# A change to a kernel

A Trainium2 kernel in Tile. Each change is traced through the code before it is run; then its result is given, and at the end why.

## The inputs

From the reference program:

~~~python
kernel_name = 'mk_conv_attn_hybrid_d4_conv_nchw256_a631f3'
~~~

The reference program's inputs, by name, type and shape:

~~~text
x: float32 [2, 256, 32, 32]
L0_conv_Wq: float32 [256, 256]
L0_conv_bq: float32 [256]
L0_conv_Wk: float32 [256, 256]
L0_conv_bk: float32 [256]
L0_conv_Wv: float32 [256, 256]
L0_conv_bv: float32 [256]
L0_conv_Wo: float32 [256, 256]
L0_conv_bo: float32 [256]
L1_conv_gn_w: float32 [256]
L1_conv_gn_b: float32 [256]
L1_conv_w_in: float32 [1536, 256]
L1_conv_w_out: float32 [256, 512]
L1_conv_b_out: float32 [256]
L2_attn_w_qkv: float32 [768, 256]
L2_attn_b_qkv: float32 [768]
L2_attn_rel_pos: float32 [8, 127]
L2_attn_w_out: float32 [256, 256]
L2_attn_b_out: float32 [256]
L2_ffn_Wr: float32 [256, 8]
L2_ffn_br: float32 [8]
L2_ffn_ln_g: float32 [8, 256]
L2_ffn_ln_b: float32 [8, 256]
L2_ffn_W1: float32 [8, 256, 1024]
L2_ffn_b1: float32 [8, 1024]
L2_ffn_W2: float32 [8, 1024, 256]
L2_ffn_b2: float32 [8, 256]
L3_attn_Wt: float32 [256, 32]
L3_attn_Wx: float32 [256, 32]
L3_attn_bh: float32 [32]
L3_attn_Wa: float32 [32, 1]
L3_attn_ba: float32 [1]
L3_ffn_gate_w: float32 [256, 8]
L3_ffn_gate_b: float32 [8]
L3_ffn_W1: float32 [8, 256, 512]
L3_ffn_b1: float32 [8, 512]
L3_ffn_W2: float32 [8, 512, 256]
L3_ffn_b2: float32 [8, 256]
~~~

## The kernel

This version passes the check below. Parts that the changes do not touch are left out, as marked.

~~~python
from contextlib import ExitStack
import numpy as np
import concourse.bacc as bacc
import concourse.bass as bass
import concourse.tile as tile
from concourse import mybir
from concourse._compat import with_exitstack
from concourse.bass_utils import run_bass_kernel_spmd
from concourse.masks import make_identity
F32 = mybir.dt.float32
I32 = mybir.dt.int32
U32 = mybir.dt.uint32
# ... lines 13 to 16 left out
P = 128
B, C, N = 2, 256, 1024
T = B * N
NT = T // P
CC = C // P
CH = 512
NCH = T // CH
WIN = 64
SHIFT = WIN // 2
E = 8
IT = N // P
TILE = 128
GROUPS = {
    (2, 0): range(0, IT), (2, 1): range(IT, NT),
    (3, 0): range(0, IT), (3, 1): range(IT, IT + IT // 2), (3, 2): range(IT + IT // 2, NT),
}
BACK = (2, 1), (3, 1)
FOLLOWS = {(2, 1), (3, 1), (3, 2)}
SLOT_TILES = {IT: 2 * N // TILE + E - 1, IT // 2: N // TILE + E - 1}
NTILES = SLOT_TILES[IT]
LANES = 3
# ... lines 38 to 47 stand in the diff
    def __init__(self, ctx, tc, ins, out):
        self.tc, self.nc, self.ins, self.out = tc, tc.nc, ins, out
        nc = self.nc
        self.const = ctx.enter_context(tc.tile_pool(name="const", bufs=1))
        self.small = ctx.enter_context(tc.tile_pool(name="small", bufs=4))
        self.ident = self.const.tile([P, P], F32, name="ident")
        make_identity(nc, self.ident)
    def load(self, pool, name, view=None, shape=None, engine=None, **kw):
        src = self.ins[name]
        if view is not None:
            src = src.rearrange(view, **kw)
        t = pool.tile(list(shape or src.shape), F32, name=f"sb_{name}")
        (engine or self.nc.sync).dma_start(out=t, in_=src)
        return t
    def load_row(self, pool, name):
        src = self.ins[name]
        t = pool.tile([P, src.shape[0]], F32, name=f"sb_{name}")
        self.nc.scalar.dma_start(out=t, in_=src.partition_broadcast(P))
        return t
    def rsqrt(self, var, eps):
        nc = self.nc
        n = var.shape[1]
# ... lines 70 to 75 left out
    def shared_attention(self, qT, kT, v, v_odd, ctx, done):
        tc, nc = self.tc, self.nc
        S, G, B, LATE = 32, P // 32, N // 32, 8
        DIRECT = (B - LATE) * S
# ... lines 80 to 83 left out
        sb = ctx.enter_context(tc.tile_pool(name="sa_sb", bufs=2))
# ... lines 85 to 87 left out
        names = "least got shift total parts scores weights late sums rec norm"
        least, got, shift, total, parts, scores, weights, late, sums, rec, norm = ({} for _ in names.split())
# ... lines 90 to 114 left out
        def reduce(m):
            h = m % 2
            nc.vector.tensor_reduce(least[m // 2][:, 1, h : h + 1], scores[m][1], AX.X, ALU.min)
            if h == 1:
                got[m // 2] = gather(least.pop(m // 2), 2, "sa_got")
        def spread_least(k):
            t = self.small.tile([S, 2], F32, name="sa_min")
            nc.vector.tensor_reduce(t, got.pop(k), AX.X, ALU.min)
            shift[k] = self.small.tile([P, 2], F32, name="sa_shift")
            for c in range(G):
                nc.sync.dma_start(out=shift[k][S * c : S * (c + 1)], in_=t)
        def weigh(m):
# ... lines 127 to 129 left out
            for r in range(2):
                nc.scalar.activation(
                    scores[m][r], scores[m][r], AF.Exp, bias=shift[m // 2][:, r : r + 1], scale=-1.0,
# ... lines 133 to 151 left out
        def value(m):
# ... lines 153 to 155 left out
            for t in range(B // 4):
                for k in range(2):
                    b = B // 2 * k + B // 4 * j + t
                    at = B * h + b
                    if b < B - LATE:
# ... lines 161 to 166 left out
                    nc.tensor.matmul(
                        sums[i][64 * k : 64 * (k + 1)], lhsT=values, rhs=w,
                        start=(h == 0 and j == 0 and t == 0), stop=(h == 1 and j == 1 and t == B // 4 - 1),
                    )
        def invert(i):
# ... lines 172 to 175 left out
            shape = [S, 4, S]
            nc.gpsimd.tensor_tensor(
                rec[i], self.ident[0:S, 0:S].unsqueeze(1).to_broadcast(shape), broadcast(r, shape), ALU.mult
# ... lines 179 to 212 left out
    def layer0(self, xT):
        tc, nc = self.tc, self.nc
        with ExitStack() as ctx:
# ... lines 216 to 219 left out
            v = big.tile([P, NT, C], F32, name="v")
# ... lines 221 to 223 left out
            ) as psum:
# ... lines 225 to 227 left out
                wo = w.tile([P, 4, C], F32, name="sb_wo")
# ... lines 229 to 243 left out
                st = xp.tile([P, CC * B, 2, 6], F32, name="gn_st")
                mv = xp.tile([P, CC * B, 2], F32, name="gn_mv")
                for c in range(CC):
                    for b in range(B):
                        for k in range(2):
                            at = b * N + k * CH
                            nc.vector.bn_stats(st[:, c * B + b, k, :], xT[:, c, at : at + CH])
                        nc.vector.bn_aggr(mv[:, c * B + b, :], st[:, c * B + b])
# ... lines 252 to 255 left out
                for c in range(CC):
                    for b in range(B):
                        j = c * B + b
# ... lines 259 to 262 left out
                for weight, to in ((wk, kT), (wq, qT)):
                    for o in range(CC):
                        for t in range(NCH):
# ... lines 266 to 273 left out
                            if to is qT:
# ... lines 275 to 287 left out
                for i in range(NT):
                    ps = psum.tile([P, C], F32, name="ps_v", tag="ps_row")
# ... lines 290 to 300 left out
                for t in range(8):
                    ps = psum.tile([P, C], F32, name="ps_v", tag="ps_row")
# ... lines 303 to 309 left out
            zero = big.tile([P, C], F32, name="zero")
            nc.gpsimd.memset(zero, 0.0)
            for slots in self.slots_in:
                for m in range(NTILES):
                    nc.gpsimd.dma_start(out=slots[m * P : (m + 1) * P, :], in_=zero)
            outs = {}
            oT = ctx.enter_context(tc.tile_pool(name="l0_oT", bufs=1))
            def done(i, sums, norm, psum):
                per = C // 32
                t, at = i // per, (i % per) * 32
                if at == 0:
                    outs[t] = oT.tile([P, 4, C], F32, name="oT")
                nc.vector.tensor_tensor(outs[t][:, :, at : at + 32], sums, norm, ALU.mult)
                if at + 32 < C:
                    return
                for o in range(CC):
                    ps = psum.tile([P, C], F32, name="ps_out", tag="ps_t")
# ... lines 327 to 331 left out
                    x = xT[:, o, t * C : (t + 1) * C]
                    nc.vector.scalar_tensor_tensor(x, ps, bo[:, o : o + 1], x, ALU.add, ALU.add)
            self.shared_attention(qT, kT, v, v_odd, ctx, done)
    def pool_stats(self, pool, psum, mv, average, tag="ps_row"):
        nc = self.nc
        n = mv.shape[1]
        out = []
        d = pool.tile([P, n], F32, name="gs_d")
        for step in range(2):
            ps = psum.tile([P, n], F32, name="ps_gs", tag=tag)
            average(ps, mv[:, :, 0] if step == 0 else d)
            got = pool.tile([P, n], F32, name=f"gs_{step}")
            nc.vector.tensor_copy(got, ps)
            out.append(got)
            if step == 0:
                nc.vector.tensor_tensor(d, mv[:, :, 0], got, ALU.subtract)
# ... lines 348 to 356 left out
    def layer1(self, xT, t, mv_t):
        tc, nc = self.tc, self.nc
        HID, S, H, QB = 512, 32, 4, 256
        BLOCKS, SLOTS = N // S, 2 * B * N // 64
        with ExitStack() as ctx:
            w = ctx.enter_context(tc.tile_pool(name="l1_w", bufs=1))
            sb = ctx.enter_context(tc.tile_pool(name="l1_sb", bufs=2))
# ... lines 364 to 368 left out
            nc.gpsimd.memset(whole, 1.0 / C)
# ... lines 370 to 375 left out
            st = w.tile([P, CC * B, 2, 6], F32, name="gn_st")
            mv = w.tile([P, CC * B, 2], F32, name="gn_mv")
            for c in range(CC):
                for b in range(B):
                    for k in range(2):
                        at = b * N + k * CH
                        nc.vector.bn_stats(st[:, c * B + b, k, :], xT[:, c, at : at + CH])
                    nc.vector.bn_aggr(mv[:, c * B + b, :], st[:, c * B + b])
            def average(ps, rows):
                for o in range(CC):
                    for c in range(CC):
                        nc.tensor.matmul(
                            ps[:, o * B : (o + 1) * B], lhsT=whole, rhs=rows[:, c * B : (c + 1) * B],
# ... lines 389 to 392 left out
            shift = w.tile([P, CC * B], F32, name="gn_shift")
            by_image = lambda a: a.rearrange("p (c b) -> p c b", b=B)
            channel = lambda a: broadcast(a, [P, CC, B])
            nc.vector.tensor_tensor(by_image(scale), by_image(scale), channel(gn_w), ALU.mult)
            nc.vector.tensor_tensor(shift, mean, scale, ALU.mult)
            nc.vector.tensor_tensor(by_image(shift), channel(gn_b), by_image(shift), ALU.subtract)
            xn, v, oT, q, k = {}, {}, {}, {}, {}
            def image(b, engine):
                xn[b] = sb.tile([P, CC, N], F32, name="xn", bufs=1)
                for c in range(CC):
                    j = c * B + b
                    to, x = xn[b][:, c, :], xT[:, c, b * N : (b + 1) * N]
                    by, plus = scale[:, j : j + 1], shift[:, j : j + 1]
                    if engine is nc.vector:
                        engine.tensor_scalar(to, x, by, plus, ALU.mult, ALU.add)
                    else:
                        engine.activation(to, x, AF.Identity, bias=plus, scale=by)
            def swap(to):
                for r in range(2):
                    nc.sync.dma_start(out=to[64 * r : 64 * r + 64, 1], in_=to[64 - 64 * r : 128 - 64 * r, 0])
            def keys(b, quad, p, half):
                def job(ps):
# ... lines 415 to 417 left out
                    to = k[b, quad][:, :, p, cols]
# ... lines 419 to 423 left out
                    def take():
                        nc.scalar.copy(to[:, 0], ps)
                        swap(to)
                    return take
                return job
            def queries(b, quad, n):
                def job(ps):
                    to = q[b, quad, n] = sb.tile([P, 2, 2, QB], F32, name="qh", bufs=3)
# ... lines 432 to 439 left out
                    def take():
                        nc.scalar.activation(to[:, 0], ps, AF.Copy, scale=-0.125)
                        swap(to)
# ... lines 443 to 463 left out
            def output(m):
                def job(ps):
# ... lines 466 to 473 left out
                    def take():
                        for o in range(CC):
                            at = b * N + n * QB
                            to = xT[:, o, at : at + QB]
                            pairs = ((to[:, P:], ps[:, o, :P]), (to[:, :P], ps[:, o, P:])) if crossed(m) else (
                                (to, ps[:, o]),
# ... lines 480 to 490 left out
            scores, least, total, shares, spread, sums = {}, {}, {}, {}, {}, {}
# ... lines 492 to 524 left out
            def invert(m):
                rec = self.small.tile([P, 8], F32, name="l1_rec")
                nc.vector.reciprocal(rec, total.pop(m))
                shares[m] = sb.tile([P, 8, S], F32, name="shares")
                shape = [P, 8, S]
                nc.gpsimd.tensor_tensor(
                    shares[m], eye.unsqueeze(1).to_broadcast(shape), broadcast(rec, shape), ALU.mult
                )
            def value(m, k):
                b, quad = m // 8, m // 4 % 2
                if k == 0:
                    sums[m] = banks("ps_o")
                    x = shares.pop(m).rearrange("p n q -> p (n q)")
# ... lines 538 to 540 left out
                x, steps = ring[:, lo : hi + 1 : hi - lo], BLOCKS // 4
                for t in range(steps * k, steps * (k + 1)):
# ... lines 543 to 563 left out
            def tokens(b, n):
                def job(ps):
# ... lines 566 to 571 left out
                    to = t[:, first : first + 2, :].rearrange("p i (c d) -> p i c d", c=CC)
                    ready.extend((first, first + 1))
                    return lambda: nc.scalar.copy(to, ps)
                return job
            def stats():
                i, st = ready.pop(0), self.small.tile([P, 6], F32, name="tok_st")
                nc.vector.bn_stats(st, t[:, i, :])
                nc.vector.bn_aggr(mv_t[:, i, :], st)
            K, Q, V, O, X = keys, queries, values, output, tokens
# ... lines 581 to 598 left out
            ready = []
            image(0, nc.vector)
            with tc.manual_schedule():
# ... lines 602 to 605 left out
                for n in range(SLOTS + 6):
# ... lines 607 to 643 left out
                    if n > SHARE and ready:
                        stats()
                while ready:
                    stats()
    def window_attention(self, t, late):
        tc, nc = self.tc, self.nc
        H, D = 8, 32
        with ExitStack() as ctx:
            w = ctx.enter_context(tc.tile_pool(name="wa_w", bufs=1))
            sb = ctx.enter_context(tc.tile_pool(name="wa_sb", bufs=2))
            psum = lambda name, bufs: ctx.enter_context(tc.tile_pool(name=name, bufs=bufs, space=PSUM))
            p_mm, p_s, p_av = psum("wa_mm", 3), psum("wa_s", 1), psum("wa_av", 1)
            late.misc = lambda shape, name: p_mm.tile(shape, F32, name=name, tag="ps_mm")
# ... lines 657 to 661 left out
            turned = w.tile([P, H, WIN], F32, name="turned")
            bias = w.tile([P, H, WIN], F32, name="bias")
            last = w.tile([P, H, WIN], F32, name="last")
            for r in range(2):
                nc.sync.dma_start(
                    out=turned[WIN * r : WIN * (r + 1)],
                    in_=bass.AP(rel.tensor, rel.offset, [[1, WIN], [2 * WIN - 1, H], [1, WIN]]),
                )
            for o in range(CC):
                nc.vector.tensor_copy(bias[:, o::CC, :], turned[:, 4 * o : 4 * o + 4, ::-1])
# ... lines 672 to 679 left out
            def normed(b):
                u = w.tile([P, IT, C], F32, name="u")
# ... lines 682 to 690 left out
                for half in range(2):
                    for c in range(CC):
                        ps = late.misc([P, 4, P], "ps_tr")
                        for j in range(4):
                            nc.tensor.transpose(ps[:, j, :], u[:, 4 * half + j, c * P : (c + 1) * P], self.ident)
                        to = uT[b][:, c, half * CH : (half + 1) * CH].rearrange("p (k t) -> p k t", t=P)
                        (nc.scalar.copy if c else nc.vector.tensor_copy)(to, ps)
                        yield
            def project(g, part):
# ... lines 700 to 702 left out
                ps = late.misc([P, CH], "ps_qk")
# ... lines 704 to 708 left out
                to = (q if part < CC else k)[g][:, part % CC, :]
                if part < CC:
                    nc.scalar.activation(to, ps, AF.Identity, bias=b_qk[:, part : part + 1])
                else:
                    nc.vector.tensor_scalar(to, ps, b_qk[:, part : part + 1], None, ALU.add)
# ... lines 714 to 742 left out
            def value(i):
                x = uT[i // IT][:, :, i % IT * P : (i % IT + 1) * P]
                v[i] = sb.tile([P, C], F32, name="va", bufs=4)
                ps = late.misc([P, C], "ps_va")
                for c in range(CC):
                    nc.tensor.matmul(
                        ps, lhsT=x[:, c, :], rhs=w_qkv[:, c, 2 * C :], start=(c == 0), stop=(c == CC - 1)
                    )
                nc.vector.tensor_tensor(v[i], ps, b_v, ALU.add)
            def turn(i):
                pT[i] = sb.tile([P, H, P], F32, name="ptT")
                for half in range(2):
                    ps = late.misc([P, H // 2, P], "ps_pt")
# ... lines 756 to 771 left out
            def output(i):
                x = o.pop(i)
                ps = late.misc([P, C], "ps_wo")
# ... lines 775 to 778 left out
                y = sb.tile([P, C], F32, name="y")
# ... lines 780 to 783 left out
            route, other = late.dispatch(2, 0), normed(1)
# ... lines 785 to 806 left out
    def run(self):
        tc, nc, ins = self.tc, self.nc, self.ins
        with ExitStack() as ctx:
            dram = ctx.enter_context(tc.tile_pool(name="slots", bufs=1, space=bass.MemoryType.DRAM))
            self.slots_in, self.slots_out = (
                [dram.tile([NTILES * TILE, C], F32, name=f"slots_{n}{b}") for b in range(B)] for n in ("in", "out")
            )
            with tc.tile_pool(name="xT", bufs=1, side="right") as xp:
                xT = xp.tile([P, CC, T], F32, name="xT")
                for b in range(B):
# ... lines 817 to 822 left out
                t = tok.tile([P, NT, C], F32, name="t")
# ... lines 824 to 826 left out
            late.run(self.window_attention(t, late))
class Late:
    def __init__(self, ctx, stack, t):
# ... lines 830 to 832 left out
        self.w = ctx.enter_context(tc.tile_pool(name="late_w", bufs=1))
        self.early = ctx.enter_context(tc.tile_pool(name="early_sb", bufs=2))
        self.made = {}
        self.u, self.uT, self.logits, self.routes, self.affine, self.kT, self.qb = ({} for _ in range(7))
        tl = lambda name, shape: self.w.tile(shape, F32, name=name)
        self.wr = {l: stack.load(self.w, n, "(c p) e -> p c e", p=P) for l, n in ((2, "wr"), (3, "gate_w"))}
        self.br = {l: stack.load_row(self.w, n) for l, n in ((2, "br"), (3, "gate_b"))}
        self.b2 = {l: stack.load(self.w, f"l{l}_b2") for l in (2, 3)}
        self.ln = stack.load(self.w, "l2_ln")
        iota = lambda t, pattern, base, step: nc.gpsimd.iota(
            t, pattern=pattern, base=base, channel_multiplier=step, allow_small_or_imprecise_dtypes=True
        )
        self.rank, self.number, self.limits = (tl(n, [P, E]) for n in ("rank", "number", "limits"))
        iota(self.number, [[1, E]], 0, 0)
        self.part = tl("part", [P, 1])
        iota(self.rank, [[-1, E]], E, 0)
        iota(self.limits, [[TILE, IT]], 0, 0)
        self.tiles = {}
        for key, tokens in GROUPS.items():
# ... lines 852 to 860 stand in the diff
        nc.gpsimd.memset(self.ones, 1.0)
        nc.gpsimd.affine_select(
            self.before, self.ones, pattern=[[1, P]], compare_op=ALU.is_ge, fill=0.0, base=-1, channel_multiplier=-1
        )
        U, R = 32, 4
        self.proj = {}
        for n in ("wt", "wx"):
            self.proj[n] = self.w.tile([P, CC, R, U], F32, name=f"sb_{n}")
            for r in range(R):
                nc.sync.dma_start(
                    out=self.proj[n][:, :, r, :], in_=self.ins[n].rearrange("(c p) u -> p c u", p=P)
                )
        self.bh, wa = (tl(f"sb_{n}", [P, 1]) for n in ("bh", "wa"))
        for r in range(R):
            for n, to in (("bh", self.bh), ("wa", wa)):
                nc.sync.dma_start(out=to[r * U : (r + 1) * U, :], in_=self.ins[n])
        self.ba = stack.load_row(self.w, "ba")
        G = U // R
        self.pick = tl("pick", [P, G, U])
# ... lines 880 to 886 left out
    def inverse_root(self, var, eps):
        nc, n = self.nc, var.shape[1]
        tl = lambda name, dt=F32: self.early.tile([P, n], dt, name=name)
        x, half, a = tl("ir_x"), tl("ir_half", I32), tl("ir_a")
        y = tl("ir_y", I32)
# ... lines 892 to 900 left out
    def norm(self, dst, src, tiles):
        nc, n = self.nc, len(tiles)
        st, mv = (self.early.tile([P, n, k], F32, name=f"n_{m}{n}") for k, m in ((6, "st"), (2, "mv")))
        for k, i in enumerate(tiles):
# ... lines 905 to 907 left out
        self.scale(dst, src, tiles, mv)
        yield 5.0
    def scale(self, dst, src, tiles, mv):
        nc = self.nc
        rs = self.inverse_root(mv[:, :, 1], 1e-5)
        for k, i in enumerate(tiles):
# ... lines 914 to 916 left out
    def channels(self, key, tiles):
        nc = self.nc
        self.uT[key] = self.early.tile([P, CC, CH], F32, name="uT")
        for c in range(CC):
            ps = self.misc([P, 4, P], "ps_tr")
            for k, i in enumerate(tiles):
                nc.tensor.transpose(ps[:, k, :], self.u[key][:, i, c * P : (c + 1) * P], self.ident)
            nc.vector.tensor_copy(self.uT[key][:, c, :].rearrange("p (k t) -> p k t", t=P), ps)
    def normed(self, key, tokens, half):
        tiles = range(4 * half, 4 * half + 4)
        if half == 0:
            self.u_of(key, len(tokens))
        yield from self.norm(
            lambda i: self.u[key][:, i, :], lambda i: self.t[:, tokens[i], :], tiles
        )
        self.channels(key, tiles)
        yield 4.0
    def u_of(self, key, n):
        self.u[key] = self.early.tile([P, IT, C], F32, name="u", bufs=3)[:, :n, :]
    def gate(self, l, b, half):
        nc, key = self.nc, (l, b)
# ... lines 938 to 940 left out
        shape, lg = [P, 4, E], self.logits[key][:, 4 * half : 4 * half + 4, :]
        ps = self.misc(shape, "ps_router")
# ... lines 943 to 948 left out
        nc.vector.tensor_tensor(lg, ps, self.br[l].unsqueeze(1).to_broadcast(shape), ALU.add)
        yield 3.0
    def dispatch(self, *key, done=0):
        l, b = key
        tokens = GROUPS[key]
        n = len(tokens)
        for half in range(done, n // 4):
            yield from self.gate(l, b, half)
        yield from self.route(key, n)
        u = self.u[key]
        if l == 2:
            yield from self.norm(lambda i: u[:, i, :], lambda i: u[:, i, :], range(n))
        p, shares, slots, rows = self.routes[key]
        nc = self.nc
        before = []
        for i in range(n):
            for slot in slots:
                ins = nc.gpsimd.indirect_dma_start(
                    out=self.stack.slots_in[b % 2],
                    out_offset=bass.IndirectOffsetOnAxis(ap=slot[:, i : i + 1], axis=0),
                    in_=u[:, i, :], in_offset=None,
                ).ins
                for other in before:
                    self.tc.declare_no_dep(ins, other, reason="a slot takes one token")
                before.append(ins)
            yield None if l == 2 else 0.5
        if l == 2:
            yield from self.shift(*key)
    def shift(self, *key):
        nc, t, l, tokens, p = self.nc, self.t, key[0], GROUPS[key], self.routes[key][0]
        for first in range(0, len(tokens), 4):
            ps = self.misc([E, 4, P], "ps_wT")
            for k in range(4):
                nc.tensor.transpose(ps[:, k, :], p[:, first + k, :], self.ident)
            wT = self.early.tile([E, 4, P], F32, name="wT", bufs=1)
            nc.vector.tensor_copy(wT, ps)
            yield
            yield
            for k in range(0, 4, 2):
                ps = self.misc([P, 2, C], "ps_b2")
                for r in range(2):
                    nc.tensor.matmul(ps[:, r, :], lhsT=wT[:, k + r, :], rhs=self.b2[l], start=True, stop=True)
                at = tokens[first + k]
                nc.vector.tensor_tensor(t[:, at : at + 2, :], t[:, at : at + 2, :], ps, ALU.add)
                yield
    def route(self, key, count):
        nc, l, lg = self.nc, key[0], self.logits[key]
        shape, slot_tiles = [P, count, E], SLOT_TILES[count]
        tl = lambda name, s=shape, dt=F32, bufs=1: self.early.tile(s, dt, name=name, bufs=bufs)
# ... lines 998 to 1004 stand in the diff
        yield soon
        yield soon
        nc.scalar.activation(lg, lg, AF.Exp)
        yield soon
        nc.vector.tensor_reduce(one, lg, AX.X, ALU.add)
        nc.vector.reciprocal(one, one)
        nc.vector.tensor_tensor(p, lg, broadcast(one, shape), ALU.mult)
        left = p
        for hot in (h0, h1):
            nc.vector.tensor_reduce(one, left, AX.X, ALU.max)
            nc.vector.tensor_tensor(eq, left, broadcast(one, shape), ALU.is_equal)
            nc.vector.tensor_tensor(eq, eq, over_tokens(self.rank), ALU.mult)
            nc.vector.tensor_reduce(one, eq, AX.X, ALU.max)
            nc.vector.tensor_tensor(hot, over_tokens(self.rank), broadcast(one, shape), ALU.is_equal)
            if hot is h0:
                nc.vector.scalar_tensor_tensor(lg, hot, -2.0, p, ALU.mult, ALU.add)
                left = lg
            yield None if l == 2 else 2.5
# ... lines 1023 to 1025 left out
        inside, counts = tl("rt_inside"), tl("rt_counts")
        for to, ones in ((inside, self.before), (counts, self.ones)):
            ps = self.misc(shape, "ps_counts")
            nc.tensor.matmul(flat(ps), lhsT=ones, rhs=flat(both), start=True, stop=True)
            nc.vector.tensor_copy(to, ps)
        yield soon
        a, k, n = tl("rt_a"), tl("rt_b"), 1
        nc.vector.tensor_copy(a, counts)
        while n < count:
            nc.vector.tensor_copy(k[:, :n], a[:, :n])
            nc.vector.tensor_tensor(k[:, n:], a[:, n:], a[:, : count - n], ALU.add)
            a, k, n = k, a, 2 * n
        total = a[:, count - 1, :]
        over, need = tl("rt_over", [P, E, count]), tl("rt_need", [P, E])
        nc.vector.tensor_tensor(
            over, broadcast(total, [P, E, count]), over_tokens(self.limits[:, :count], [P, E, count]), ALU.is_gt
        )
        nc.vector.tensor_reduce(need, over, AX.X, ALU.add)
        yield soon
        ends, spare, n = tl("rt_ends", [P, E]), tl("rt_spare", [P, E]), 1
        nc.vector.tensor_copy(ends, need)
        while n < E:
            nc.vector.tensor_copy(spare[:, :n], ends[:, :n])
            nc.vector.tensor_tensor(spare[:, n:], ends[:, n:], ends[:, : E - n], ALU.add)
            ends, spare, n = spare, ends, 2 * n
        nc.vector.tensor_tensor(spare, ends, need, ALU.subtract)
        nc.vector.tensor_scalar(spare, spare, float(TILE), None, ALU.mult)
        nc.vector.tensor_tensor(k, a, counts, ALU.subtract)
        nc.vector.tensor_tensor(k, k, inside, ALU.add)
        nc.vector.tensor_tensor(k, k, over_tokens(spare), ALU.add)
        slots, shares = [], []
# ... lines 1057 to 1063 stand in the diff
        whose, index = tl("rt_whose", shape_t), tl("rt_index", [P, slot_tiles])
        nc.vector.tensor_tensor(whose, over_tokens(ends, shape_t), broadcast(self.tiles[slot_tiles, key in BACK][:, :slot_tiles], shape_t), ALU.is_le)
        nc.vector.tensor_reduce(index, whose, AX.X, ALU.add)
        nc.vector.tensor_scalar(index, index, float(E - 1), None, ALU.min)
        if l == 2:
            nc.vector.tensor_tensor(
                whose, over_tokens(self.number, shape_t), broadcast(index, shape_t), ALU.is_equal
            )
        same, latest = tl("rt_same", [P, slot_tiles]), self.latest[l]
        nc.vector.tensor_tensor(
            same[:, LANES:], index[:, LANES:], index[:, : slot_tiles - LANES], ALU.is_equal
        )
        if key in FOLLOWS:
# ... lines 1077 to 1083 stand in the diff
        nc.vector.scalar_tensor_tensor(index, same, float(E * P), index, ALU.mult, ALU.add)
        rows = tl("rt_rows", [P, slot_tiles], U32, 2)
        nc.vector.tensor_copy(rows, index)
        yield soon
        if l == 2:
            picked = tl("rt_picked", shape_t)
            self.affine[key] = tl("rt_affine", [P, 2 * CC, slot_tiles], F32, 2)
            table = self.ln.rearrange("p a c e -> p (a c) e")
            for n in range(2 * CC):
                nc.vector.tensor_tensor(picked, whose, over_tokens(table[:, n, :], shape_t), ALU.mult)
                nc.vector.tensor_reduce(self.affine[key][:, n, :], picked, AX.X, ALU.add)
                yield
        nc.vector.tensor_tensor(p, p, both, ALU.mult)
        if l == 2:
            nc.vector.tensor_reduce(one, p, AX.X, ALU.add)
            nc.vector.reciprocal(one, one)
# ... lines 1100 to 1106 stand in the diff
    def experts(self, *key):
        nc, sb, (l, b) = self.nc, self.sb, key
        packed = [self.ins[f"l{l}_{n}"] for n in ("up", "down")]
        hid = {2: 1024, 3: 512}[l]
        HB = hid // P
        slot_tiles = SLOT_TILES[len(GROUPS[key])]
        rows = self.routes[key][3]
        xs, ys = self.stack.slots_in[b % 2], self.stack.slots_out[b % 2]
        raw, turned, hidden, waiting, back = {}, {}, {}, [], key in BACK
# ... lines 1116 to 1122 stand in the diff
                bounds_check=E * P - 1, oob_is_err=False,
            )
        def inputs(m):
            if m >= slot_tiles:
                return
            raw[m] = sb.tile([P, C], F32, name="xr", bufs=3)
            at = slot_tile(m, slot_tiles, back) * TILE
            nc.sync.dma_start(out=raw[m], in_=xs[at : at + TILE, :])
        def turn(m):
            if m >= slot_tiles:
                return
            x, ps = sb.tile([P, CC, TILE], F32, name="xe"), self.p_x.tile([P, CC, TILE], F32, name="ps_x")
            r = raw.pop(m)
            for c in range(CC):
                nc.tensor.transpose(ps[:, c, :], r[:, c * P : (c + 1) * P], self.ident)
            if l == 2:
                at = self.affine[key][:, :, m : m + 1]
                for c in range(CC):
                    nc.vector.tensor_scalar(
                        x[:, c, :], ps[:, c, :], at[:, c], at[:, CC + c], ALU.mult, ALU.add
                    )
            else:
                nc.vector.tensor_copy(x, ps)
            turned[m] = x
        def activate():
            while waiting:
# ... lines 1149 to 1155 stand in the diff
            ps = self.p_h.tile([P, 4, TILE], F32, name="ps_h")
            for j in range(4):
                at = (4 * k + j) * P
                for c in range(CC):
                    nc.tensor.matmul(
                        ps[:, j, :], lhsT=a[:, c, at : at + P], rhs=x[:, c, :],
                        start=(c == 0), stop=(c == CC - 1),
                    )
            h = sb.tile([P, 4, TILE], F32, name="hb")
            nc.vector.tensor_tensor(h, ps, broadcast(b1[:, 4 * k : 4 * k + 4], [P, 4, TILE]), ALU.add)
            activate()
# ... lines 1167 to 1173 stand in the diff
                    ps, lhsT=h[:, j, :], rhs=w2[:, j, :], start=(j == 0), stop=(j == HB - 1)
                )
            y = sb.tile([P, C], F32, name="y")
            nc.vector.tensor_copy(y, ps)
            at = slot_tile(m, slot_tiles, back) * TILE
            nc.sync.dma_start(out=ys[at : at + TILE, :], in_=y)
        for m in range(3):
            inputs(m)
            fetch(m, 0)
            if m < 2:
                fetch(m, 1)
        yield 0.1
        turn(0)
        for k in range(HB // 4):
            up(0, k)
            if k == 0:
                turn(1)
            yield
        for m in range(slot_tiles):
# ... lines 1193 to 1195 left out
            if m + 1 < slot_tiles:
                for k in range(HB // 4):
# ... lines 1198 to 1205 left out
    def collect(self, *key):
        nc, sb, t, (l, b) = self.nc, self.sb, self.t, key
        tokens, wide = GROUPS[key], key in ((2, 0), (3, 2))
        shares, slots = self.routes[key][1:3]
        n, got = len(tokens), {}
        def place(i):
            if not wide:
                return [sb.tile([P, C], F32, name="got", bufs=8) for _ in slots]
            if i % 2 == 0:
                self.wide = sb.tile([P, 2, CH], F32, name="th", bufs=8)
            return [self.wide[:, i % 2, k * C : (k + 1) * C] for k in range(2)]
        def gather(i):
            got[i] = place(i)
            for y, slot in zip(got[i], slots):
                nc.gpsimd.indirect_dma_start(
                    out=y, out_offset=None, in_=self.stack.slots_out[b % 2],
                    in_offset=bass.IndirectOffsetOnAxis(ap=slot[:, i : i + 1], axis=0),
                )
        def add(i):
            to = t[:, tokens[i], :]
# ... lines 1226 to 1232 stand in the diff
                )
            nc.vector.bn_stats(st[0][:, i % 4, :], to)
            nc.vector.bn_aggr(mv[i // 4][:, i % 4, :], st[0][:, i % 4, :])
        a, st, mv = ("a", b), {}, {}
        scale = lambda half: self.scale(
            lambda i: self.u[a][:, i, :], lambda i: t[:, tokens[i], :], range(4 * half, 4 * half + 4), mv[half]
        )
        channels = lambda half: self.channels(a, range(4 * half, 4 * half + 4))
        if l == 2:
            self.u_of(a, n)
# ... lines 1243 to 1256 stand in the diff
                gather(i)
            yield 8.5
            for i in range(n):
                add(i)
                yield 2.5
                if i == 3:
                    scale(0)
                if i == 5:
                    channels(0)
                if i == 6:
                    self.project(b, 0)
            yield 1.0
        else:
            for i in range(4):
                gather(i)
            yield 15.0
            for i in range(4):
                add(i)
                gather(i + 4)
                yield 2.5
            scale(0)
            yield 5.0
            channels(0)
            yield 4.0
            self.project(b, 0)
            yield 5.0
            for i in range(4, n):
                add(i)
                yield 1.5
        scale(1)
        yield 4.5
        channels(1)
        yield 3.0
        self.project(b, 1)
        yield 4.0
    def finish(self, i):
        nc, b, at = self.nc, i // IT, i % IT * P
        ps, y = self.misc([P, CC, P], "ps_f"), self.sb.tile([P, C], F32, name="got", bufs=8)
        for c in range(CC):
            nc.tensor.transpose(ps[:, c, :], self.t[:, i, c * P : (c + 1) * P], self.ident)
        y = y.rearrange("p (c n) -> p c n", c=CC)
        nc.vector.tensor_copy(y, ps)
        to = self.stack.out[b].rearrange("(c p) n -> p c n", p=P)
        n = min(P, N - SHIFT - at)
        nc.sync.dma_start(out=to[:, :, at + SHIFT : at + SHIFT + n], in_=y[:, :, :n])
        if n < P:
            nc.sync.dma_start(out=to[:, :, : P - n], in_=y[:, :, n:])
    def project(self, b, half):
        nc, U, R = self.nc, 32, 4
        if half == 0:
            self.qb[b] = self.sb.tile([P, IT, U], F32, name="qb")
            self.kT[b] = self.sb.tile([P, N], F32, name="kT")
        cols = slice(half * CH, (half + 1) * CH)
        for n in ("wx", "wt"):
            ps = self.misc([P, CH], "ps_p")
            for c in range(CC):
                nc.tensor.matmul(
                    ps, lhsT=self.proj[n][:, c].rearrange("p r u -> p (r u)"), rhs=self.uT["a", b][:, c, :],
                    start=(c == 0), stop=(c == CC - 1),
                )
# ... lines 1317 to 1326 left out
    def additive(self, b):
        nc, sb, U, G = self.nc, self.sb, 32, 8
# ... lines 1329 to 1332 left out
        def tanh(s):
            tanhs[s] = []
            for c in range(P // U):
# ... lines 1336 to 1338 left out
                tanhs[s].append(h)
# ... lines 1340 to 1356 left out
        def softmax(tiles):
            cols = slice(tiles[0], tiles[-1] + 1)
            nc.vector.tensor_scalar(m[:, cols], m[:, cols], self.ba, None, ALU.add)
            nc.vector.tensor_scalar(nb[:, cols], m[:, cols], -1.0, self.ba, ALU.mult, ALU.add)
            for i in tiles:
                nc.scalar.activation(
                    p[i], p[i], AF.Exp, bias=nb[:, i : i + 1], accum_out=total[:, i : i + 1]
                )
                jobs.extend([lambda i=i: turn(i), lambda i=i: values(i)])
        def turn(i):
            pT[i] = sb.tile([P, N // P, P], F32, name="ptT", bufs=1)
            x = p.pop(i)
            for g in range(2):
                ps = self.misc([P, 4, P], "ps_pt")
# ... lines 1371 to 1374 left out
        def values(i):
            nc.vector.reciprocal(rec[:, i : i + 1], total[:, i : i + 1])
            av, x = self.misc([P, C], "ps_v"), pT.pop(i)
            for j in range(N // P):
                nc.tensor.matmul(
                    av, lhsT=x[:, j, :], rhs=self.u["a", b][:, j, :], start=(j == 0), stop=(j == N // P - 1)
                )
            to = self.t[:, b * IT + i, :]
            nc.vector.scalar_tensor_tensor(to, av, rec[:, i : i + 1], to, ALU.mult, ALU.add)
            if i == IT // 2 - 1:
                self.issued.add(f"A{b} half")
        batches = {3: range(4), 6: range(4, 7), 7: range(7, 8)}
        ready = None
        for s in range(IT * G + 1):
            if s < IT * G:
                tanh(s)
            if ready is not None:
                softmax(ready)
                ready = None
            if s > 0:
                products(s - 1)
                if s % G == 0:
                    ready = batches.get(s // G - 1)
# ... lines 1398 to 1406 stand in the diff
    def run(self, route):
        psum = lambda name, bufs: self.ctx.enter_context(self.tc.tile_pool(name=name, bufs=bufs, space=PSUM))
        p_m = psum("lt_m", 2)
        self.sb = self.ctx.enter_context(self.tc.tile_pool(name="late_sb", bufs=2))
        self.misc = lambda shape, name: p_m.tile(shape, F32, name=name, tag="ps_m")
        self.p_x, self.p_h, self.p_y, self.p_e = psum("lt_x", 1), psum("lt_h", 2), psum("lt_y", 1), psum("lt_e", 1)
        self.loaded = [
            [self.sb.tile([P, WIDEST[k]], F32, name=f"ew{k}", bufs=LANES) for k in range(2)] for _ in range(LANES)
        ]
        plan = {
# ... lines 1417 to 1440 stand in the diff
        now = min(at.values())
        def merge(until):
            nonlocal now
            while at:
                name = min((n for n in at if self.issued.issuperset(plan[n][1])), key=at.get)
                if at[name] >= until:
                    return
                step, _, _, apart = plan[name]
                now = max(now, at[name])
                wait = next(step, False)
                if wait is False:
                    del at[name]
                    self.issued.add(name)
                else:
                    wait = apart if wait is None else wait
                    at[name] = now + (wait(now) if callable(wait) else wait)
        merge(plan["E21"][2])
        engines = mybir.EngineType
        with self.tc.manual_schedule(engines={engines.PE, engines.Activation, engines.DVE}):
            merge(float("inf"))
@with_exitstack
def stack_kernel(ctx: ExitStack, tc: tile.TileContext, ins, out):
    Stack(ctx, tc, ins, out).run()
def _columns(a):
    return np.asarray(a).reshape(-1, P).T
def _rows(w, *columns):
    rows = np.asarray(w).reshape(E, -1, P, w.shape[-1]).transpose(0, 2, 1, 3).reshape(E * P, -1)
    cols = [np.asarray(v).reshape(E, -1, P).transpose(0, 2, 1).reshape(E * P, -1) for v in columns]
    return np.concatenate([rows, *cols], axis=1)
def _laid_out(i):
    a = {k: np.asarray(v) for k, v in i.items()}
    return {
        "x": a["x"].reshape(B, C, N),
# ... lines 1474 to 1487 left out
        "b_qk": _columns(a["L2_attn_b_qkv"][: 2 * C]),
        "b_v": a["L2_attn_b_qkv"][2 * C :],
# ... lines 1490 to 1509 left out
def kernel(**inputs):
    nc = bacc.Bacc("TRN2", target_bir_lowering=False, num_devices=1)
    arrays, ins = {}, {}
    for name, a in _laid_out(inputs).items():
        a = np.ascontiguousarray(a)
        arrays[f"in_{name}"] = a
        ins[name] = nc.dram_tensor(
            f"in_{name}", a.shape, mybir.dt.from_np(a.dtype), kind="ExternalInput"
        ).ap()
    out = nc.dram_tensor("out", (B, C, N), F32, kind="ExternalOutput").ap()
# ... lines 1520 to 1522 left out
    return r.results[0]["out"].reshape(B, C, 32, 32)
~~~

## The check

Each version is built for the chip and then run in the instruction-level simulator with its race detector on. The run must end, and the outputs must be finite and agree with the reference within bounds. A version can fail by a data race, a semaphore race, a deadlock, NaN or inf, wrong values, a read of memory that it has not written, or a refusal by the build. The simulator fills memory that was never written with NaN and refuses most reads of bytes that still belong to an earlier tile. Tile gives a tile its slot at its first write; tiles of one tag take their slots in the order in which the code first writes them, while other ready work may be reordered; a deadlock over slots is found when the kernel is built.

## Change 1, to the kernel above

~~~diff
--- before.py
+++ after.py
@@ -38,10 +38,8 @@
 MASKED = -1.0e30
 WIDEST = 1024 * CC + 1024 // P, 1024 * CC
 def slot_tile(m, n, back):
-    at = m % LANES * -(-n // LANES) + m // LANES
-    return n - 1 - at if back else at
-def lane(m, back):
-    return LANES - 1 - m % LANES if back else m % LANES
+    run, length = m % LANES, (n - 1 - m % LANES) // LANES + 1
+    return run * -(-n // LANES) + (length - 1 - m // LANES if back else m // LANES)
 def broadcast(ap, shape):
     return ap.unsqueeze(len(shape) - 1).to_broadcast(shape)
 class Stack:
@@ -852,9 +850,10 @@
             n, back = SLOT_TILES[len(tokens)], key in BACK
             if (n, back) in self.tiles:
                 continue
-            run, way = -(-n // LANES), -1 if back else 1
-            self.tiles[n, back] = tl(f"tiles{n}{'back' if back else ''}", [P, run * LANES])
-            iota(self.tiles[n, back], [[way, run], [way * run, LANES]], n - 1 if back else 0, 0)
+            steps, to = -(-n // LANES), tl(f"tiles{n}{'back' if back else ''}", [P, LANES * -(-n // LANES)])
+            for m in range(LANES):
+                iota(to[:, m::LANES], [[-1 if back else 1, steps]], slot_tile(m, n, back), 0)
+            self.tiles[n, back] = to
         self.latest = {l: tl(f"latest{l}", [P, LANES]) for l in (2, 3)}
         iota(self.part, [[0, 1]], 0, 1)
         self.before, self.ones = tl("before", [P, P]), tl("ones", [P, P])
@@ -998,7 +997,7 @@
         over_tokens = lambda a, s=shape: a.unsqueeze(1).to_broadcast(s)
         one = tl("rt_one", [P, count])
         eq, h0, h1 = (tl(f"rt_{n}") for n in ("eq", "h0", "h1"))
-        p = tl("rt_p", bufs=2)
+        p = tl("rt_p", bufs=3)
         nc.vector.tensor_reduce(one, lg, AX.X, ALU.max)
         nc.vector.tensor_tensor(lg, lg, broadcast(one, shape), ALU.subtract)
         soon = None if l == 2 else 1.0
@@ -1057,7 +1056,7 @@
         for n, hot in enumerate((h0, h1)):
             nc.vector.tensor_tensor(lg, hot, k, ALU.mult)
             nc.vector.tensor_reduce(one, lg, AX.X, ALU.add)
-            slots.append(tl(f"rt_slot{n}", [P, count], U32, 2))
+            slots.append(tl(f"rt_slot{n}", [P, count], U32, 3))
             nc.vector.tensor_copy(slots[n], one)
         yield soon
         shape_t = [P, slot_tiles, E]
@@ -1077,7 +1076,7 @@
             nc.vector.tensor_tensor(same[:, :LANES], index[:, :LANES], latest, ALU.is_equal)
         else:
             nc.vector.memset(same[:, :LANES], 0.0)
-        at = {lane(m, key not in BACK): m for m in range(slot_tiles - LANES, slot_tiles)}
+        at = {m % LANES: m for m in range(slot_tiles - LANES, slot_tiles)}
         for m in range(LANES):
             nc.vector.tensor_copy(latest[:, m : m + 1], index[:, at[m] : at[m] + 1])
         nc.vector.tensor_scalar(index, index, float(P), self.part, ALU.mult, ALU.add)
@@ -1100,7 +1099,7 @@
             nc.vector.tensor_tensor(p, p, broadcast(one, shape), ALU.mult)
         for n, hot in enumerate((h0, h1)):
             nc.vector.tensor_tensor(hot, hot, p, ALU.mult)
-            shares.append(tl(f"rt_share{n}", [P, count], F32, 2))
+            shares.append(tl(f"rt_share{n}", [P, count], F32, 3))
             nc.vector.tensor_reduce(shares[n], hot, AX.X, ALU.add)
         self.routes[key] = p, shares, slots, rows
         yield soon
@@ -1116,7 +1115,7 @@
         def fetch(m, k):
             if m >= slot_tiles:
                 return
-            w, width = self.loaded[lane(m, back)][k], packed[k].shape[1]
+            w, width = self.loaded[m % LANES][k], packed[k].shape[1]
             nc.gpsimd.indirect_dma_start(
                 out=w[:, :width], out_offset=None, in_=packed[k],
                 in_offset=bass.IndirectOffsetOnAxis(ap=rows[:, m : m + 1], axis=0),
@@ -1149,7 +1148,7 @@
                 to, x = waiting.pop()
                 nc.scalar.activation(to, x, AF.Gelu)
         def up(m, k):
-            w, x = self.loaded[lane(m, back)][0], turned[m]
+            w, x = self.loaded[m % LANES][0], turned[m]
             a, b1 = w[:, : CC * hid].rearrange("p (c h) -> p c h", c=CC), w[:, CC * hid : CC * hid + HB]
             if k == 0:
                 hidden[m] = sb.tile([P, 8, TILE], F32, name="h")
@@ -1167,7 +1166,7 @@
             waiting.append((hidden[m][:, 4 * k : 4 * k + 4, :], h))
         def down(m):
             h = hidden.pop(m)
-            w2 = self.loaded[lane(m, back)][1][:, : HB * C].rearrange("p (j d) -> p j d", j=HB)
+            w2 = self.loaded[m % LANES][1][:, : HB * C].rearrange("p (j d) -> p j d", j=HB)
             ps = self.p_y.tile([P, C], F32, name="ps_y")
             for j in range(HB):
                 nc.tensor.matmul(
@@ -1226,7 +1225,7 @@
             for y, share in zip(got.pop(i), shares):
                 nc.vector.scalar_tensor_tensor(to, y, share[:, i : i + 1], to, ALU.mult, ALU.add)
             if l == 3:
-                return self.finish(tokens[i])
+                return
             if i % 4 == 0:
                 st[0], mv[i // 4] = (
                     self.early.tile([P, 4, k], F32, name=f"n_{m}4") for k, m in ((6, "st"), (2, "mv"))
@@ -1243,14 +1242,15 @@
         if l == 3:
             for i in range(4):
                 gather(i)
-            yield 9.0 if wide else 16.0
+            yield 9.0 if wide else 18.0
             for i in range(n):
                 add(i)
                 if i + 4 < n:
                     gather(i + 4)
                 yield 2.5
+                self.finish(tokens[i])
                 if i == 3 and n > 4:
-                    yield 9.0
+                    yield 12.0
             return
         if wide:
             for i in range(n):
@@ -1398,9 +1398,12 @@
             yield
             if jobs:
                 jobs.pop(0)()
+        if b + 1 < B:
+            self.issued.add(f"A{b} tanh")
+            yield 9.0
+        softmax(ready)
         self.issued.add(f"A{b} tanh")
-        yield 9.0
-        softmax(ready)
+        yield 4.0
         while jobs:
             jobs.pop(0)()
             yield
@@ -1417,24 +1420,24 @@
             "D20": (route, (), -12, 0.86),
             "E20": (self.experts(2, 0), ("D20",), 0, 2.4),
             "D21": (self.dispatch(2, 1), (), 5, 3.45),
-            "E21": (self.experts(2, 1), ("D21", "E20"), 172, lambda now: 2.43 if now < 205 else 4.8),
+            "E21": (self.experts(2, 1), ("D21", "E20"), 172, lambda now: 2.43 if now < 205 else 4.4),
             "C20": (self.collect(2, 0), ("E20",), 172, 2.0),
             "A0": (self.additive(0), ("C20",), 211, 4.75),
             "N30": (self.gate(3, 0, 0), ("A0 half",), 420, 6.0),
-            "C21": (self.collect(2, 1), ("E21",), 471, 2.0),
-            "A1": (self.additive(1), ("C21", "A0 tanh"), 515, 4.6),
+            "C21": (self.collect(2, 1), ("E21",), 456, 2.0),
+            "A1": (self.additive(1), ("C21", "A0 tanh"), 500, 4.6),
             "D30": (self.dispatch(3, 0, done=1), ("A0", "N30"), 515, 2.0),
-            "E30": (self.experts(3, 0), ("D30",), 582, 4.4),
-            "B30": (self.shift(3, 0), ("D30",), 650, 6.0),
+            "E30": (self.experts(3, 0), ("D30",), 600, 4.4),
+            "B30": (self.shift(3, 0), ("D30",), 660, 6.0),
             "D31": (self.dispatch(3, 1), ("A1 half", "D30"), 725, 2.0),
-            "C30": (self.collect(3, 0), ("E30", "B30"), 790, 2.0),
-            "E31": (self.experts(3, 1), ("D31", "E30", "A1 tanh"), 825, 1.9),
+            "C30": (self.collect(3, 0), ("E30", "B30"), 800, 2.0),
+            "E31": (self.experts(3, 1), ("D31", "E30", "A1 tanh"), 800, 1.9),
             "B31": (self.shift(3, 1), ("D31",), 780, 3.0),
-            "D32": (self.dispatch(3, 2), ("A1", "D31", "C30"), 830, 2.0),
-            "E32": (self.experts(3, 2), ("D32", "E31"), 880, 1.9),
-            "C31": (self.collect(3, 1), ("E31", "B31"), 890, 2.0),
-            "B32": (self.shift(3, 2), ("D32",), 900, 3.0),
-            "C32": (self.collect(3, 2), ("E32", "B32"), 940, 2.0),
+            "D32": (self.dispatch(3, 2), ("A1", "D31"), 800, 2.0),
+            "E32": (self.experts(3, 2), ("D32", "E31"), 860, 1.9),
+            "C31": (self.collect(3, 1), ("E31", "B31", "C30"), 870, 2.0),
+            "B32": (self.shift(3, 2), ("D32",), 885, 3.0),
+            "C32": (self.collect(3, 2), ("E32", "B32"), 920, 2.0),
         }
         self.issued = set()
         at = {name: step[2] for name, step in plan.items()}
~~~

### Trace

1. Hunks in diff order.
 - `slot_tile` is rewritten and `lane` is removed: the order in which expert tiles are visited.
 - `self.tiles[n, back]` is filled by three strided `iota` calls, with the same width as before.
 - `rt_p`, `rt_slot{n}` and `rt_share{n}` go from 2 to 3 buffers.
 - `at` for `latest` becomes `m % LANES`.
 - `fetch`, `up` and `down` take `self.loaded[m % LANES]`.
 - `add` no longer calls `finish` for l == 3.
 - In `collect`, `finish(tokens[i])` moves behind `gather(i + 4)` and a `yield`; waits change. Tag `got` is touched.
 - `additive` has a different tail: `A{b} tanh` is marked earlier for b = 0.
 - Plan times and prerequisites change; D32 drops C30, C31 gains C30.

2. Is the new `slot_tile` still a bijection? For n = 23, the run lengths `(22 - r) // 3 + 1` are 8, 8, 7 for r = 0, 1, 2, starting at 0, 8, 16. Forward visits cover 0..7, 8..15, 16..22. Backward, m = 0 gives 7, m = 1 gives 15, m = 2 gives 16 + 6 = 22, m = 21 gives 0, m = 20 gives 16. For n = 15 there are three runs of 5. All tiles are covered once, so this closes.

3. Does the table agree? `to` is 3 * 8 = 24 or 3 * 5 = 15 columns wide. `to[:, m::LANES]` has 8 or 5 elements, matching `[[±1, steps]]`, with base `slot_tile(m, n, back)`. Backward with m = 2 runs 22 down to 15; the eighth element is column 23, cut off by `[:, :slot_tiles]`. Every column is written before a read. GpSimd writing strided SBUF is an ordinary access. Closed.

4. Is a skipped weight fetch still valid across groups? After E20 the last tiles are 20, 21, 22 in lanes 2, 0, 1, and `at` = {2: 20, 0: 21, 1: 22}. `latest[:, m]` is therefore the expert left in lane m. Group (2,1) compares `index[:, :3]`, lanes 0, 1, 2, with it. For n = 15 the last tiles 12, 13, 14 are lanes 0, 1, 2. Inside a group the comparison is with m - 3, the same lane. `latest` is compared before it is overwritten, and copied before `index` is scaled. E30, E31, E32 remain chained, as do their dispatches. Closed.

5. Third buffers: `rt_p` grows by at most 8 * 8 * 4 = 256 bytes per partition, the slots and shares by four times 32 bytes before padding. With three slots, (3,2) takes what (2,1) left, whose readers end with C21. `rt_rows` keeps 2, so (3,2) needs E30's fetches done; that depends on step 6.

6. D32 no longer waits for C30, and both use index `b % 2 == 0` in `slots_in` and `slots_out`. Can D32 scatter into `slots_in[0]` before E30 has issued its reads? E30 starts at 600 and, judging by E20's pacing, makes about two steps per tile, some 47 steps at 4.4, ending near 806. A0's 65 steps from about 213 at 4.75 put `A0 tanh` near 522; A1 then needs 65 * 4.6 = 299 and a tail, ending near 835. D32 needs A1, so its scatter is emitted after E30. Some lines of those loops are left out, so the times are estimates, but the margin is near 30.

7. E32 writes `slots_out[0]`. C30 gathers from it, with the first gathers near 806 and the last at about 832. E32 needs E31, whose 15 tiles at about two steps of 1.9 end near 880. Program order is kept as long as C30 proceeds, and Tile tracks the DRAM tiles.

8. The tail of `additive`: for b = 0, `A0 tanh` is marked, then 9.0, `softmax(ready)`, 4.0, jobs. For b = 1, `softmax(ready)` precedes the mark. `ready` was set at s = 64 from batch 7, `range(7, 8)`, so it is not None. The second `add` of the same name is harmless to a set. Closed.

9. Now `collect` and the tag `got`. `place` for a group that is not wide gives `sb.tile([P, C], F32, name="got", bufs=8) for _ in slots`, two tiles per token. `finish` takes `self.sb.tile([P, C], F32, name="got", bufs=8)` from the same pool and name. C30 is key (3, 0), which is absent from `((2, 0), (3, 2))`, so it is not wide, with n = 8. Are eight slots enough in the new order?
 - `for i in range(4): gather(i)`: 8 tiles, all eight slots held.
 - i = 0: `add(0)` reads the two tiles of token 0; 6 remain live (tokens 1, 2, 3).
 - `gather(4)`: 2 new tiles, so 8 are live (tokens 1, 2, 3, 4).
 - `yield 2.5`, then `self.finish(tokens[0])`: its `y` is a ninth tile, first written by `nc.vector.tensor_copy(y, ps)`.
 - Only then i = 1: `add(1)`, the first reader of token 1's tiles.

10. Can anything free a slot for that `y`? Tokens 1 to 4 are read only by `add(1)` to `add(4)`, each a `nc.vector.scalar_tensor_tensor` emitted after the copy. C30 runs inside `self.tc.manual_schedule(engines={engines.PE, engines.Activation, engines.DVE})`, so VectorE keeps the written order; the Trainium skill's PSUM page also states that VectorE's queue is strict FIFO. The copy waits for a release that `add(1)` must give, and `add(1)` stands behind the copy on the same engine.

11. Could `y` take its slot before `gather(4)`? Tiles of one tag are first written in code order, and the code writes `gather(4)`'s two tiles before `y`. The two slots freed by `add(0)` therefore go to token 4. Could another process release a `got` slot? C21's tiles were read long before C30. C31 waits for C30. C30 fills the ring by itself, so other users can only make it tighter.

12. Check against the passing order: `add(0)` called `finish` at once, so `y` took one of the two freed slots. `gather(4)` then needed one further slot, which `y`'s output DMA gave back without any later VectorE instruction. The move behind `gather(i + 4)` removes exactly that escape.

13. The other l = 3 collects: C31 has n = 4, so `i + 4 < n` is never true; after `add(0)` two slots are free for `y`. C32 is wide and gathers into `th`, leaving `got` to `finish`. Only C30 is affected, already at its first token.

14. Weighing: the tile order, table, weight reuse and relaxed plan close, step 6 by estimated pacing. The ninth `got` tile in C30 does not depend on plan times: eight slots are held by unread tokens 1 to 4, and the only releases lie behind the blocked copy. This cycle over slots should be found when the kernel is built, before any value is computed. The forecast is a deadlock.

Verdict before the run: it deadlocks (chance of passing: 6 in 100).

### Result

The version deadlocked.

~~~text
DeadlockException: Deadlock detected!
Tile xr_30051 (needed by I-30052, InstDMACopy from kernel.py::1129) is waiting for a slot of tag 'xr' (without tag= or offset=, a tile's tag is its name) of pool 'late_sb' (bufs=3); all of that tag's slots are held by xr_29860, xr_29939, xr_30000.
Tile got_29881 (needed by I-29884, InstTensorCopy from kernel.py::1298) is waiting for a slot of tag 'got' (without tag= or offset=, a tile's tag is its name) of pool 'late_sb' (bufs=8); all of that tag's slots are held by got_29708, got_29709, got_29716, got_29717, got_29724, got_29725, got_29800, got_29801.
Tile ps_pt_29911 (needed by I-29912, InstMatmult from kernel.py::1373) is waiting for a slot of tag 'ps_m' of pool 'lt_m' (bufs=2); all of that tag's slots are held by ps_f_29880, ps_pt_29905.
If the tiles on a line above must be live at the same time, raise bufs= for their tag or give some of them another tag.
  line 1523, in kernel: with tile.TileContext(nc) as tc:
~~~

## Trying a fix

Steps 9 to 11 found this: got_29881, needed by I-29884, is the `y` of `finish`; got_29708 to got_29725 are tokens 1 to 3, got_29800 and got_29801 token 4. The ps_m line follows from the blocked copy, the xr line likely too. `y` must precede `gather(i + 4)`.

~~~diff
--- before.py
+++ after.py
@@ -1246,8 +1246,8 @@
             for i in range(n):
                 add(i)
+                yield 2.5
+                self.finish(tokens[i])
                 if i + 4 < n:
                     gather(i + 4)
-                yield 2.5
-                self.finish(tokens[i])
                 if i == 3 and n > 4:
                     yield 12.0
~~~

After `add(i)` six `got` tiles stay live, so `y` is the seventh and the first gather tile the eighth. The second waits only for an earlier `y`'s output DMA, which needs no later VectorE work. `finish` still follows the yield, and no space is added. Gathers are written 2.5 later, still well before E32 writes `slots_out[0]`. The remaining risk is a hidden fault in the relaxed plan or in the left-out lines. Chance of passing: 82 in 100.

The patched version passed the check.

The run confirms that the patched version builds and passes the check; it was not run on a chip. The patch cures the fault and keeps `finish` behind the yield, but gives up the early issue of `gather(i + 4)`. "`y` must precede" is too strong: more slots or a separate tag could do. The ps_m line, and "well before E32 writes", rest partly on left-out lines. No other printed place needs mending.

## Why change 1 failed

The rule comes from the message: a tile waits while all slots of its tag are held. The wait cannot end if every release that could serve it stands behind the waiting instruction on an engine whose written order is kept. Before the change, `return self.finish(tokens[i])` ran inside `add`, before `gather(i + 4)`: `y` took a freed slot, and its output DMA returned it without further VectorE work.

On a chip. The build stops while the instructions are being ordered, so no program exists and nothing reaches a chip.

The trace in hindsight. The forecast was right; steps 9 to 12 decided it, and they hold.

One item of step 1 is false: for b = 0 `A0 tanh` is not marked earlier but where it was, before `yield 9.0` and `softmax(ready)`; only for b = 1 does the mark move behind `softmax(ready)`. Step 8 reads this tail correctly, and the forecast does not rest on it.

Steps 6 and 7 rested on estimated pacing, since lines of the `experts` loop are left out; the deadlock itself tests none of it. The patched version changes only the place of `gather(i + 4)` and passed the check. For the simulator that settles the doubts about the relaxed plan, with those about tile order, the `latest` lanes and the buffer counts, for that version as a whole; no run tested one of these hunks alone. The trace named no second fault, and the run showed none.

To carry over. When a call that takes a tile is moved past another allocation of the same tag, recount the live tiles at its first write. If they exceed the slots, check whether some release can come without that write, or whether all of them lie behind it on an engine whose order is fixed.
